# A change to a kernel

A Trainium2 kernel in Tile. Each change is traced through the code before it is run; then its result is given, and at the end why.

## The inputs

From the reference program:

~~~python
kernel_name = 'mk_seq_postln_d1_jaxref_r4_c802eb'
_drawn_inputs = setup_inputs
def setup_inputs(seed: int=0):
    np.random.seed(seed)
    _w = jnp.asarray
    def _L0_attn_setup():
        import jax, jax.numpy as jnp
        import numpy as np
        import math
        D_MODEL = 512
        NUM_HEADS = 16
        HEAD_DIM = D_MODEL // NUM_HEADS
        key = jax.random.key(seed)
        k_x, k_wqkv, k_bqkv, k_wo, k_bo = jax.random.split(key, 5)
        B, S = (2, 512)
        scale = 1.0 / math.sqrt(D_MODEL)
        return {'x': jax.random.normal(k_x, (B, S, D_MODEL), dtype=jnp.float32), 'w_qkv': jax.random.normal(k_wqkv, (3 * D_MODEL, D_MODEL), dtype=jnp.float32) * scale, 'b_qkv': jax.random.normal(k_bqkv, (3 * D_MODEL,), dtype=jnp.float32) * 0.01, 'w_out': jax.random.normal(k_wo, (D_MODEL, D_MODEL), dtype=jnp.float32) * scale, 'b_out': jax.random.normal(k_bo, (D_MODEL,), dtype=jnp.float32) * 0.01}
    _L0_attn_in = _L0_attn_setup()
    def _L0_ffn_setup():
        import jax, jax.numpy as jnp
        import numpy as np
        @jax.custom_vjp
        def ste_sign(x):
            return jnp.sign(x)
        def _ste_fwd(x):
            return (jnp.sign(x), None)
        def _ste_bwd(_, g):
            return (g,)
        ste_sign.defvjp(_ste_fwd, _ste_bwd)
        D_MODEL = 512
        D_HIDDEN = 2048
        key = jax.random.key(seed)
        k_x, k_up, k_dn = jax.random.split(key, 3)
        x = jax.random.normal(k_x, (2, 512, D_MODEL), dtype=jnp.float32)
        up_weight = jax.random.normal(k_up, (D_HIDDEN, D_MODEL), dtype=jnp.float32) * 0.02
        down_weight = jax.random.normal(k_dn, (D_MODEL, D_HIDDEN), dtype=jnp.float32) * 0.02
        up_scale = jnp.ones((D_HIDDEN,), dtype=jnp.float32)
        down_scale = jnp.ones((D_MODEL,), dtype=jnp.float32)
        output_scale = jnp.ones((1,), dtype=jnp.float32)
        return {'x': x, 'up_weight': up_weight, 'down_weight': down_weight, 'up_scale': up_scale, 'down_scale': down_scale, 'output_scale': output_scale}
    _L0_ffn_in = _L0_ffn_setup()
    _d = {'L0_attn_x': _L0_attn_in['x'], 'L0_attn_w_qkv': _L0_attn_in['w_qkv'], 'L0_attn_b_qkv': _L0_attn_in['b_qkv'], 'L0_attn_w_out': _L0_attn_in['w_out'], 'L0_attn_b_out': _L0_attn_in['b_out'], 'L0_ffn_up_weight': _L0_ffn_in['up_weight'], 'L0_ffn_down_weight': _L0_ffn_in['down_weight'], 'L0_ffn_up_scale': _L0_ffn_in['up_scale'], 'L0_ffn_down_scale': _L0_ffn_in['down_scale'], 'L0_ffn_output_scale': _L0_ffn_in['output_scale']}
    _x0 = _d['L0_attn_x']
    _d['L0_attn_x'] = jax.random.normal(jax.random.fold_in(jax.random.key(seed), 1), (2, 1024, 512), dtype=_x0.dtype)
    del _x0
    return _d
def setup_inputs(seed=0):
    import zlib
    import numpy as np
    out = dict(_drawn_inputs(seed))
    spreads = {'L0_ffn_up_scale': (1.0, 0.2), 'L0_ffn_down_scale': (1.0, 0.2)}
    factors = {'L0_attn_b_qkv': 6.112, 'L0_attn_b_out': 6.961}
    for name, (base, spread) in spreads.items():
        noise = np.random.default_rng([zlib.crc32(name.encode()), seed]).standard_normal(out[name].shape)
        drawn = base * np.exp(spread * noise) if base else spread * noise
        out[name] = jnp.asarray(drawn.astype(out[name].dtype))
    for name, factor in factors.items():
        out[name] = (out[name] * factor).astype(out[name].dtype)
    return out
~~~

## The kernel

This version passes the check below.

~~~python
import math
from contextlib import ExitStack
import concourse.bass as bass
import concourse.tile as tile
from concourse import mybir
from concourse.bass import ts
from concourse.masks import make_identity
from concourse._compat import with_exitstack
F32 = mybir.dt.float32
F32R = mybir.dt.float32r
AF = mybir.ActivationFunctionType
ALU = mybir.AluOpType
AX = mybir.AxisListType
PSUM = bass.MemoryType.PSUM
P = 128
EPS = 1e-5
MASKED = -3.0e38
@with_exitstack
def kernel_body(
    ctx: ExitStack,
    tc: tile.TileContext,
    x: bass.AP,
    xT: bass.AP,
    w_qkvT: bass.AP,
    b_qkvP: bass.AP,
    b_v: bass.AP,
    w_outT: bass.AP,
    b_out: bass.AP,
    up_wT: bass.AP,
    down_wT: bass.AP,
    up_scaleP: bass.AP,
    down_scale: bass.AP,
    output_scale: bass.AP,
    out: bass.AP,
    B: int,
    H: int,
):
    nc = tc.nc
    NT, D = x.shape
    F = up_wT.shape[1]
    S = NT // B
    HD = D // H
    NC = D // P
    HPC = P // HD
    NQ = S // P
    NFC = F // P
    TB = 512
    TPB = TB // P
    scale = 1.0 / math.sqrt(HD)
    NU = HPC
    const = ctx.enter_context(tc.tile_pool(name="const", bufs=1))
    ident = const.tile([P, P], F32, tag="ident", name="ident")
    make_identity(nc, ident)
    mask = const.tile([P, P], F32, tag="mask", name="mask")
    nc.gpsimd.memset(mask, 0.0)
    nc.gpsimd.affine_select(
        out=mask,
        in_=mask,
        compare_op=ALU.is_ge,
        fill=MASKED,
        base=0,
        pattern=[[-1, P]],
        channel_multiplier=1,
    )
    epst = const.tile([P, 1], F32, tag="eps", name="epst")
    nc.gpsimd.memset(epst, EPS)
    bqk = const.tile([P, b_qkvP.shape[1]], F32, tag="bqk", name="bqk")
    nc.gpsimd.dma_start(bqk, b_qkvP)
    ups = const.tile([P, NFC], F32, tag="ups", name="ups")
    nc.gpsimd.dma_start(ups, up_scaleP)
    osc = const.tile([P, 1], F32, tag="osc", name="osc")
    nc.gpsimd.dma_start(osc, output_scale.to_broadcast([P, 1]))
    bo = const.tile([P, D], F32, tag="bo", name="bo")
    nc.gpsimd.dma_start(bo, b_out.to_broadcast([P, D]))
    x1 = [const.tile([P, NQ, D], F32, tag=f"x1_{b}", name=f"x1_{b}") for b in range(B)]
    with ExitStack() as c1:
        right = c1.enter_context(ExitStack())
        wp = right.enter_context(tc.tile_pool(name="wqkv", bufs=2, side="right"))
        xp = right.enter_context(tc.tile_pool(name="xT", bufs=1, side="right"))
        hl = right.enter_context(tc.tile_pool(name="halves", bufs=1, side="right"))
        kq = c1.enter_context(tc.tile_pool(name="stacks", bufs=2))
        vp = c1.enter_context(tc.tile_pool(name="v", bufs=2))
        wop = c1.enter_context(tc.tile_pool(name="wout", bufs=1))
        pbuf = c1.enter_context(tc.tile_pool(name="probs", bufs=4))
        ptb = c1.enter_context(tc.tile_pool(name="probsT", bufs=4))
        sm = c1.enter_context(tc.tile_pool(name="small", bufs=6))
        rows = c1.enter_context(tc.tile_pool(name="rows", bufs=1))
        ap = c1.enter_context(tc.tile_pool(name="atT", bufs=1))
        p_sc = c1.enter_context(tc.tile_pool(name="p_sc", bufs=2, space=PSUM))
        p_t = c1.enter_context(tc.tile_pool(name="p_t", bufs=2, space=PSUM))
        p_o = c1.enter_context(tc.tile_pool(name="p_o", bufs=1, space=PSUM))
        p_f = c1.enter_context(tc.tile_pool(name="p_f", bufs=1, space=PSUM))
        load = {"DVE": 0.0, "ACT": 0.0}
        def evict(out, in_, n):
            cost = {"DVE": 60 + n / 0.96, "ACT": 170 + n / 1.2}
            e = min(load, key=lambda k: load[k] + cost[k])
            load[e] += cost[e]
            if e == "DVE":
                nc.vector.tensor_copy(out, in_)
            else:
                nc.scalar.copy(out, in_)
        xts, weights, made = {}, {}, {}
        def load_x(b):
            t = xp.tile([P, NC, S], F32, tag="xT", name=f"xT_{b}")
            for c in range(NC):
                for t0 in range(0, S, TB):
                    nc.sync.dma_start(
                        t[:, c, t0 : t0 + TB], xT[ts(c, P), b * S + t0 : b * S + t0 + TB]
                    )
            xts[b] = t
        def load_w(b, e):
            w = wp.tile([P, NC, 3, P], F32, tag="w", name=f"w_{b}_{e}")
            for n in (1, 0, 2):
                nc.scalar.dma_start(
                    w[:, :, n, :],
                    w_qkvT[:, n * D + e * P : n * D + (e + 1) * P].rearrange(
                        "(c p) f -> p c f", p=P
                    ),
                )
            weights[b, e] = w
        def project(b, e):
            if e == 0:
                load_x(b)
            load_w(b, e)
            xt, w = xts[b], weights.pop((b, e))
            stacks = []
            for n in (1, 0):
                hi = hl.tile([P, S], F32R, tag="hi", name=f"hi_{b}_{e}_{n}")
                lo = hl.tile([P, S], F32R, tag="lo", name=f"lo_{b}_{e}_{n}")
                for t0 in range(0, S, TB):
                    ps = p_f.tile([P, TB], F32, tag="f", name=f"ps_{b}_{e}_{n}_{t0}")
                    for c in range(NC):
                        nc.tensor.matmul(
                            ps,
                            lhsT=w[:, c, n, :],
                            rhs=xt[:, c, t0 : t0 + TB],
                            start=(c == 0),
                            stop=(c == NC - 1),
                        )
                        if c < NC - 1:
                            yield 4
                    full = hl.tile([P, TB], F32, tag="full", name=f"full_{b}_{e}_{n}_{t0}", bufs=2)
                    bias = bqk[:, n * NC + e : n * NC + e + 1]
                    if n == 0:
                        nc.vector.tensor_scalar(full, ps, bias, scale, ALU.add, ALU.mult)
                    else:
                        nc.scalar.activation(full, ps, AF.Identity, bias=bias)
                    h = hi[:, t0 : t0 + TB]
                    nc.gpsimd.tensor_copy(h, full)
                    nc.gpsimd.tensor_tensor(
                        lo[:, t0 : t0 + TB], full, h.bitcast(F32), ALU.subtract
                    )
                    yield 4
                st = kq.tile([P, NU, S], F32R, tag=f"st{n}", name=f"st_{b}_{e}_{n}")
                for g in range(4):
                    half = (hi, lo)[g % 2 if n else g // 2]
                    for u in range(NU):
                        nc.sync.dma_start(
                            st[ts(g, HD), u, :].bitcast(F32), half[ts(u, HD), :].bitcast(F32)
                        )
                stacks.append(st)
            v = vp.tile([P, NQ, P], F32, tag="v", name=f"v_{b}_{e}")
            for t0 in range(0, NQ, 4):
                ps = p_f.tile([P, 4, P], F32, tag="f", name=f"ps_{b}_{e}_v_{t0}")
                for t in range(4):
                    for c in range(NC):
                        nc.tensor.matmul(
                            ps[:, t, :],
                            lhsT=xt[:, c, ts(t0 + t, P)],
                            rhs=w[:, c, 2, :],
                            start=(c == 0),
                            stop=(c == NC - 1),
                        )
                        if (t, c) != (3, NC - 1):
                            yield 1
                evict(v[:, t0 : t0 + 4, :], ps, 4 * P)
                yield 1
            made[b, e] = (stacks[1], stacks[0], v)
        PROJECT = 2 * 2 * NC * 4 + NQ * NC
        wout = wop.tile([P, NC, D], F32, tag="wout", name="wout")
        class Unit:
            def __init__(self, b, e, i, heads):
                self.e, self.i, self.heads = e, i, heads
                self.n = f"{b}_{e}_{i}_{heads[0]}"
                self.N, self.W = (i + 1) * P, 2 * TB // len(heads)
                self.q4, self.k4, self.v = made[b, e]
            def scores(self):
                i, N, W, n, G = self.i, self.N, self.W, self.n, len(self.heads)
                sc = p_sc.tile([P, 2 * TB], F32, tag="sc", name=f"sc_{n}")
                for j, u in enumerate(self.heads):
                    for k0 in range(0, N, TB):
                        k1 = min(k0 + TB, N)
                        nc.tensor.matmul(
                            sc[:, j * W + k0 : j * W + k1],
                            lhsT=self.q4[:, u, ts(i, P)],
                            rhs=self.k4[:, u, k0:k1],
                            start=True,
                            stop=True,
                        )
                        if (j, k1) != (G - 1, N):
                            yield
                sc3 = sc.rearrange("p (g w) -> p g w", g=G)
                nc.vector.tensor_tensor(
                    sc3[:, :, ts(i, P)],
                    sc3[:, :, ts(i, P)],
                    mask[:, None, :].to_broadcast([P, G, P]),
                    ALU.add,
                )
                nm = sm.tile([P, G], F32, tag="nm", name=f"nm_{n}")
                nc.vector.tensor_reduce(nm, sc3[:, :, :N], AX.X, ALU.max, negate=True)
                pr = pbuf.tile([P, 2 * TB], F32, tag="pr", name=f"pr_{n}")
                sums = sm.tile([P, G], F32, tag="sums", name=f"sums_{n}")
                for j in range(G):
                    nc.scalar.activation(
                        pr[:, j * W : j * W + N],
                        sc[:, j * W : j * W + N],
                        AF.Exp,
                        bias=nm[:, j : j + 1],
                        accum_out=sums[:, j : j + 1],
                    )
                nc.vector.reciprocal(sums, sums)
                for j in range(G):
                    nc.gpsimd.tensor_scalar(
                        pr[:, j * W : j * W + N],
                        pr[:, j * W : j * W + N],
                        sums[:, j : j + 1],
                        1.0,
                        ALU.mult,
                        ALU.mult,
                    )
                self.pr = pr
                load["DVE"] += 400 + G * (P + N) / 0.96
                load["ACT"] += G * (390 + N / 1.2)
                yield
            def transposes(self):
                n, W = self.n, self.W
                blocks = [
                    j * W + k * P for j in range(len(self.heads)) for k in range(self.i + 1)
                ]
                pt = self.pt = ptb.tile([P, 8, P], F32, tag="pt", name=f"pt_{n}")
                for g in range(0, len(blocks), 4):
                    some = blocks[g : g + 4]
                    tp = p_t.tile([P, 4, P], F32, tag="tp", name=f"tp_{n}_{g}")
                    for k, at in enumerate(some):
                        nc.tensor.transpose(tp[:, k, :], self.pr[:, at : at + P], ident)
                        if k < len(some) - 1:
                            yield
                    m = len(some)
                    evict(pt[:, g : g + m, :], tp[:, :m, :], m * P)
                    yield
        class Step:
            def __init__(self, b, e, i, groups):
                self.b, self.e, self.i = b, e, i
                self.units = [Unit(b, e, i, g) for g in groups]
                self.cost = 128 * sum(len(g) for g in groups) * (i + 1)
            def values(self):
                b, e, i = self.b, self.e, self.i
                if self.units[0].heads[0] == 0:
                    po[b, e, i] = p_o.tile([P, P], F32, tag="po", name=f"po_{b}_{e}_{i}")
                to, v = po[b, e, i], self.units[0].v
                each = [
                    (u, x.pt, j * (i + 1))
                    for x in self.units
                    for j, u in enumerate(x.heads)
                ]
                for k in range(i + 1):
                    for u, pt, at in each:
                        nc.tensor.matmul(
                            to[ts(u, HD), :],
                            lhsT=v[:, k, ts(u, HD)],
                            rhs=pt[:, at + k, :],
                            start=(k == 0),
                            stop=(k == i),
                        )
                if self.units[-1].heads[-1] == NU - 1:
                    nc.vector.tensor_scalar(
                        atT[b][:, e, ts(i, P)],
                        po.pop((b, e, i)),
                        bqk[:, 2 * NC + e : 2 * NC + e + 1],
                        None,
                        ALU.add,
                    )
                    if e == NC - 1:
                        out_of_heads.append(output(b, i))
        po, atT, out_of_heads, mv = {}, {}, [], {}
        def output(b, i):
            xb = rows.tile([P, D], F32, tag="xb", name=f"xb_{b}_{i}")
            nc.sync.dma_start(xb, x[ts(b * NQ + i, P), :])
            nc.gpsimd.tensor_tensor(xb, xb, bo, ALU.add)
            yield 4
            py = p_f.tile([P, D], F32, tag="f", name=f"py_{b}_{i}")
            for c in range(NC):
                nc.tensor.matmul(
                    py,
                    lhsT=atT[b][:, c, ts(i, P)],
                    rhs=wout[:, c, :],
                    start=(c == 0),
                    stop=(c == NC - 1),
                )
                if c < NC - 1:
                    yield 4
            y = x1[b][:, i, :]
            nc.vector.tensor_tensor(y, py, xb, ALU.add)
            st = sm.tile([P, 6], F32, tag="st", name=f"st_{b}_{i}")
            nc.vector.bn_stats(st, y)
            nc.vector.bn_aggr(mv[b][:, i, :], st)
            if i == NQ - 1:
                m, yb = mv[b], x1[b]
                rs = sm.tile([P, NQ], F32, tag="rs", name=f"rs_{b}")
                nc.scalar.activation(rs, m[:, :, 1], AF.Sqrt, bias=epst)
                nc.vector.reciprocal(rs, rs)
                for t in range(NQ):
                    nc.vector.tensor_scalar(
                        yb[:, t, :],
                        yb[:, t, :],
                        m[:, t, 0:1],
                        rs[:, t : t + 1],
                        ALU.subtract,
                        ALU.mult,
                    )
            yield 4
        chunks = [(b, e) for b in range(B) for e in range(NC)]
        HALVES = {0: [[[0, 1, 2, 3]]], 1: [[[0, 1, 2, 3]]]}
        HALVES |= {i: [[[0, 1]], [[2, 3]]] for i in (2, 3)}
        HALVES |= {i: [[[0], [1]], [[2], [3]]] for i in range(4, NQ)}
        ALL = 128 * NU * NQ * (NQ + 1) / 2
        filler, owed = iter(()), 0.0
        def fill(budget):
            nonlocal owed
            owed += budget
            while owed > 0:
                if out_of_heads:
                    got = next(out_of_heads[0], None)
                    if got is None:
                        out_of_heads.pop(0)
                        continue
                else:
                    got = next(filler, None)
                    if got is None:
                        owed = 0.0
                        return
                owed -= got
        def between(first, second, budget):
            a, z = list(first), list(second)
            n = max(len(a), len(z), 1)
            done = [0, 0]
            for k in range(n):
                for s, gens in enumerate((a, z)):
                    want = (k + 1) * len(gens) // n
                    while done[s] < want:
                        gens[done[s]]()
                        done[s] += 1
                fill(budget / n)
        def products(gen, n):
            return [lambda: next(gen)] * n
        def run(step, before, budget):
            n = max(len(step.units) if step else 0, len(before.units) if before else 0)
            for k in range(n):
                a, z = [], []
                if step and k < len(step.units):
                    u = step.units[k]
                    a = products(u.scores(), len(u.heads) * (1 if u.N <= TB else 2))
                if before and k < len(before.units):
                    u = before.units[k]
                    z = products(u.transposes(), len(u.heads) * (u.i + 1))
                between(a, z, budget / n)
        for got in project(0, 0):
            pass
        nc.sync.dma_start(wout, w_outT.rearrange("(c p) e -> p c e", p=P))
        late = []
        for at, (b, e) in enumerate(chunks):
            if e == 0:
                atT[b] = ap.tile([P, NC, S], F32, tag="atT", name=f"atT_{b}")
                mv[b] = sm.tile([P, NQ, 2], F32, tag=f"mv{b}", name=f"mv_{b}", bufs=1)
            if at + 1 < len(chunks):
                filler = project(*chunks[at + 1])
            if at == 0:
                fill(0.3 * PROJECT)
            steps = [Step(b, e, i, g) for i in range(NQ) for g in HALVES[i]]
            for s in steps:
                run(s, late[-1] if late else None, PROJECT * s.cost / ALL)
                if len(late) == 2:
                    late.pop(0).values()
                late.append(s)
            fill(2 * PROJECT)
            owed = 0.0
        run(None, late[-1], 0)
        for s in late:
            s.values()
        for gen in out_of_heads:
            for got in gen:
                pass
        out_of_heads.clear()
    upp = ctx.enter_context(tc.tile_pool(name="up", bufs=1))
    up = [upp.tile([P, NC, TB], F32R, tag=f"up{g}", name=f"up{g}") for g in range(F // TB)]
    raw = ctx.enter_context(tc.tile_pool(name="raw", bufs=2))
    def load_signs(dst, src):
        w = raw.tile([P, NC, TB], F32, tag="raw", name="raw")
        nc.sync.dma_start(w, src.rearrange("(c p) f -> p c f", p=P))
        nc.scalar.activation(dst, w, AF.Sign)
    for g in range(F // TB):
        load_signs(up[g], up_wT[:, ts(g, TB)])
    dnp = ctx.enter_context(tc.tile_pool(name="down", bufs=1))
    xtp = ctx.enter_context(tc.tile_pool(name="x1T", bufs=2))
    hp = ctx.enter_context(tc.tile_pool(name="hid", bufs=4))
    op = ctx.enter_context(tc.tile_pool(name="outs", bufs=3))
    sm2 = ctx.enter_context(tc.tile_pool(name="small2", bufs=4))
    p_x = ctx.enter_context(tc.tile_pool(name="p_x", bufs=2, space=PSUM))
    p_u = ctx.enter_context(tc.tile_pool(name="p_u", bufs=2, space=PSUM))
    p_d = ctx.enter_context(tc.tile_pool(name="p_d", bufs=1, space=PSUM))
    dsc = dnp.tile([P, D], F32, tag="dsc", name="dsc")
    nc.gpsimd.dma_start(dsc, down_scale.to_broadcast([P, D]))
    NG = NFC // 4
    down = [dnp.tile([P, 4, D], F32R, tag=f"dn{g}", name=f"dn{g}") for g in range(NG)]
    def turn(tb):
        b, t0 = divmod(tb * TPB, NQ)
        hi = xtp.tile([P, NC, TB], F32R, tag="x1H", name=f"x1H_{tb}")
        lo = xtp.tile([P, NC, TB], F32R, tag="x1L", name=f"x1L_{tb}")
        for t in range(TPB):
            tp = p_x.tile([P, NC, P], F32, tag="tp", name=f"tpx_{tb}_{t}")
            for c in range(NC):
                nc.tensor.transpose(tp[:, c, :], x1[b][:, t0 + t, ts(c, P)], ident)
            nc.scalar.copy(hi[:, :, ts(t, P)], tp)
            nc.vector.tensor_tensor(
                lo[:, :, ts(t, P)], tp, hi[:, :, ts(t, P)].bitcast(F32), ALU.subtract
            )
        return hi, lo
    parts = turn(0)
    for g in range(NG):
        load_signs(down[g], down_wT[g * 4 * P : (g + 1) * 4 * P, :])
    BEHIND = 2
    for tb in range(NT // TB):
        b, t0 = divmod(tb * TPB, NQ)
        hi, lo = parts
        pds = [p_d.tile([P, D], F32, tag=f"pd{t}", name=f"pd_{tb}_{t}") for t in range(TPB)]
        hids = {}
        def second(f):
            hh, hl = hids.pop(f)
            for t in range(TPB):
                for n, h in enumerate((hh, hl)):
                    nc.tensor.matmul(
                        pds[t],
                        lhsT=h[:, ts(t, P)],
                        rhs=down[f // 4][:, f % 4, :],
                        start=(f == 0 and n == 0),
                        stop=(f == NFC - 1 and n == 1),
                    )
        for f in range(NFC):
            pu = p_u.tile([P, TB], F32, tag="pu", name=f"pu_{tb}_{f}")
            for c in range(NC):
                for n, xp in enumerate((hi, lo)):
                    nc.tensor.matmul(
                        pu,
                        lhsT=up[f // TPB][:, c, ts(f % TPB, P)],
                        rhs=xp[:, c, :],
                        start=(c == 0 and n == 0),
                        stop=(c == NC - 1 and n == 1),
                    )
            hf = hp.tile([P, TB], F32, tag="hf", name=f"hf_{tb}_{f}")
            nc.scalar.activation(hf, pu, AF.Relu, scale=ups[:, f : f + 1])
            hh = hp.tile([P, TB], F32R, tag="hh", name=f"hh_{tb}_{f}")
            nc.vector.tensor_copy(hh, hf)
            hl = hp.tile([P, TB], F32R, tag="hl", name=f"hl_{tb}_{f}")
            nc.vector.tensor_tensor(hl, hf, hh.bitcast(F32), ALU.subtract)
            hids[f] = hh, hl
            if f >= BEHIND:
                second(f - BEHIND)
        if tb + 1 < NT // TB:
            parts = turn(tb + 1)
        for f in range(NFC - BEHIND, NFC):
            second(f)
        for t in range(TPB):
            y = op.tile([P, D], F32, tag="y", name=f"y_{tb}_{t}")
            nc.vector.scalar_tensor_tensor(y, pds[t], osc, dsc, ALU.mult, ALU.mult)
            nc.gpsimd.tensor_tensor(y, y, x1[b][:, t0 + t, :], ALU.add)
            st = sm2.tile([P, 6], F32, tag="st", name=f"st2_{tb}_{t}")
            nc.vector.bn_stats(st, y)
            m = sm2.tile([P, 2], F32, tag="m", name=f"m2_{tb}_{t}")
            nc.vector.bn_aggr(m, st)
            rs = sm2.tile([P, 1], F32, tag="rs", name=f"rs2_{tb}_{t}")
            nc.scalar.activation(rs, m[:, 1:2], AF.Sqrt, bias=epst)
            nc.vector.reciprocal(rs, rs)
            nc.vector.tensor_scalar(y, y, m[:, 0:1], rs, ALU.subtract, ALU.mult)
            nc.sync.dma_start(out[ts(tb * TPB + t, P), :], y)
def kernel(
    L0_attn_x,
    L0_attn_w_qkv,
    L0_attn_b_qkv,
    L0_attn_w_out,
    L0_attn_b_out,
    L0_ffn_up_weight,
    L0_ffn_down_weight,
    L0_ffn_up_scale,
    L0_ffn_down_scale,
    L0_ffn_output_scale,
):
    import numpy as np
    import concourse.bacc as bacc
    from concourse.bass_utils import run_bass_kernel_spmd
    heads = 16
    x = np.asarray(L0_attn_x)
    B, S, D = x.shape
    x = x.reshape(B * S, D)
    b_qkv, up_scale = np.asarray(L0_attn_b_qkv), np.asarray(L0_ffn_up_scale)
    arrays = {
        "x": x,
        "xT": x.T,
        "w_qkvT": np.asarray(L0_attn_w_qkv).T,
        "b_qkvP": b_qkv.reshape(-1, P).T,
        "b_v": b_qkv[2 * D :].reshape(1, D),
        "w_outT": np.asarray(L0_attn_w_out).T,
        "b_out": np.asarray(L0_attn_b_out).reshape(1, D),
        "up_wT": np.asarray(L0_ffn_up_weight).T,
        "down_wT": np.asarray(L0_ffn_down_weight).T,
        "up_scaleP": up_scale.reshape(-1, P).T,
        "down_scale": np.asarray(L0_ffn_down_scale).reshape(1, D),
        "output_scale": np.asarray(L0_ffn_output_scale).reshape(1, 1),
    }
    arrays = {f"in_{k}": np.ascontiguousarray(a) for k, a in arrays.items()}
    nc = bacc.Bacc("TRN2", target_bir_lowering=False, num_devices=1)
    args = [
        nc.dram_tensor(k, a.shape, mybir.dt.from_np(a.dtype), kind="ExternalInput").ap()
        for k, a in arrays.items()
    ]
    args.append(nc.dram_tensor("out_0", x.shape, F32, kind="ExternalOutput").ap())
    with tile.TileContext(nc) as tc:
        kernel_body(tc, *args, B=B, H=heads)
    r = run_bass_kernel_spmd(nc, [arrays], core_ids=[0])
    return r.results[0]["out_0"].reshape(B, S, D)
~~~

## The check

Each version is built for the chip and then run in the instruction-level simulator with its race detector on. The run must end, and the outputs must be finite and agree with the reference within bounds. A version can fail by a data race, a semaphore race, a deadlock, NaN or inf, wrong values, a read of memory that it has not written, or a refusal by the build. The simulator fills memory that was never written with NaN and refuses most reads of bytes that still belong to an earlier tile. Tile gives a tile its slot at its first write; tiles of one tag take their slots in the order in which the code first writes them, while other ready work may be reordered; a deadlock over slots is found when the kernel is built.

## Change 1, to the kernel above

~~~diff
--- before.py
+++ after.py
@@ -74,6 +74,7 @@
     nc.gpsimd.dma_start(bo, b_out.to_broadcast([P, D]))
     x1 = [const.tile([P, NQ, D], F32, tag=f"x1_{b}", name=f"x1_{b}") for b in range(B)]
     with ExitStack() as c1:
+        c1.enter_context(tc.manual_schedule(engines={mybir.EngineType.PE}))
         right = c1.enter_context(ExitStack())
         wp = right.enter_context(tc.tile_pool(name="wqkv", bufs=2, side="right"))
         xp = right.enter_context(tc.tile_pool(name="xT", bufs=1, side="right"))
@@ -91,6 +92,12 @@
         p_o = c1.enter_context(tc.tile_pool(name="p_o", bufs=1, space=PSUM))
         p_f = c1.enter_context(tc.tile_pool(name="p_f", bufs=1, space=PSUM))
         load = {"DVE": 0.0, "ACT": 0.0}
+        bank = {"held": False}
+        def hold(shape, name):
+            bank["held"] = True
+            return p_f.tile(shape, F32, tag="f", name=name)
+        def drop():
+            bank["held"] = False
         def evict(out, in_, n):
             cost = {"DVE": 60 + n / 0.96, "ACT": 170 + n / 1.2}
             e = min(load, key=lambda k: load[k] + cost[k])
@@ -128,7 +135,7 @@
                 hi = hl.tile([P, S], F32R, tag="hi", name=f"hi_{b}_{e}_{n}")
                 lo = hl.tile([P, S], F32R, tag="lo", name=f"lo_{b}_{e}_{n}")
                 for t0 in range(0, S, TB):
-                    ps = p_f.tile([P, TB], F32, tag="f", name=f"ps_{b}_{e}_{n}_{t0}")
+                    ps = hold([P, TB], f"ps_{b}_{e}_{n}_{t0}")
                     for c in range(NC):
                         nc.tensor.matmul(
                             ps,
@@ -145,6 +152,7 @@
                         nc.vector.tensor_scalar(full, ps, bias, scale, ALU.add, ALU.mult)
                     else:
                         nc.scalar.activation(full, ps, AF.Identity, bias=bias)
+                    drop()
                     h = hi[:, t0 : t0 + TB]
                     nc.gpsimd.tensor_copy(h, full)
                     nc.gpsimd.tensor_tensor(
@@ -161,7 +169,7 @@
                 stacks.append(st)
             v = vp.tile([P, NQ, P], F32, tag="v", name=f"v_{b}_{e}")
             for t0 in range(0, NQ, 4):
-                ps = p_f.tile([P, 4, P], F32, tag="f", name=f"ps_{b}_{e}_v_{t0}")
+                ps = hold([P, 4, P], f"ps_{b}_{e}_v_{t0}")
                 for t in range(4):
                     for c in range(NC):
                         nc.tensor.matmul(
@@ -174,6 +182,7 @@
                         if (t, c) != (3, NC - 1):
                             yield 1
                 evict(v[:, t0 : t0 + 4, :], ps, 4 * P)
+                drop()
                 yield 1
             made[b, e] = (stacks[1], stacks[0], v)
         PROJECT = 2 * 2 * NC * 4 + NQ * NC
@@ -255,6 +264,10 @@
                 self.cost = 128 * sum(len(g) for g in groups) * (i + 1)
             def values(self):
                 b, e, i = self.b, self.e, self.i
+                if b not in atT:
+                    while out_of_heads:
+                        fill(1)
+                    atT[b] = ap.tile([P, NC, S], F32, tag="atT", name=f"atT_{b}")
                 if self.units[0].heads[0] == 0:
                     po[b, e, i] = p_o.tile([P, P], F32, tag="po", name=f"po_{b}_{e}_{i}")
                 to, v = po[b, e, i], self.units[0].v
@@ -288,7 +301,7 @@
             nc.sync.dma_start(xb, x[ts(b * NQ + i, P), :])
             nc.gpsimd.tensor_tensor(xb, xb, bo, ALU.add)
             yield 4
-            py = p_f.tile([P, D], F32, tag="f", name=f"py_{b}_{i}")
+            py = hold([P, D], f"py_{b}_{i}")
             for c in range(NC):
                 nc.tensor.matmul(
                     py,
@@ -301,6 +314,7 @@
                     yield 4
             y = x1[b][:, i, :]
             nc.vector.tensor_tensor(y, py, xb, ALU.add)
+            drop()
             st = sm.tile([P, 6], F32, tag="st", name=f"st_{b}_{i}")
             nc.vector.bn_stats(st, y)
             nc.vector.bn_aggr(mv[b][:, i, :], st)
@@ -325,21 +339,21 @@
         HALVES |= {i: [[[0], [1]], [[2], [3]]] for i in range(4, NQ)}
         ALL = 128 * NU * NQ * (NQ + 1) / 2
         filler, owed = iter(()), 0.0
+        current = None
         def fill(budget):
-            nonlocal owed
+            nonlocal owed, current
             owed += budget
             while owed > 0:
-                if out_of_heads:
-                    got = next(out_of_heads[0], None)
-                    if got is None:
-                        out_of_heads.pop(0)
-                        continue
+                if current is None or not bank["held"]:
+                    current = out_of_heads[0] if out_of_heads else filler
+                got = next(current, None)
+                if got is not None:
+                    owed -= got
+                elif current is filler:
+                    owed = 0.0
+                    return
                 else:
-                    got = next(filler, None)
-                    if got is None:
-                        owed = 0.0
-                        return
-                owed -= got
+                    out_of_heads.pop(0)
         def between(first, second, budget):
             a, z = list(first), list(second)
             n = max(len(a), len(z), 1)
@@ -370,7 +384,6 @@
         late = []
         for at, (b, e) in enumerate(chunks):
             if e == 0:
-                atT[b] = ap.tile([P, NC, S], F32, tag="atT", name=f"atT_{b}")
                 mv[b] = sm.tile([P, NQ, 2], F32, tag=f"mv{b}", name=f"mv_{b}", bufs=1)
             if at + 1 < len(chunks):
                 filler = project(*chunks[at + 1])
~~~

### Trace

1. The hunks, in order.
- `tc.manual_schedule(engines={PE})` is entered first in `c1`, so TensorE follows code order through the attention part.
- `bank`, `hold` and `drop` are added. `hold` creates tag `f` of `p_f` (bufs=1, one bank).
- In `project`, both `ps` tiles come from `hold`, and `drop()` follows the evacuation.
- `values` creates `atT[b]` lazily, after a `while out_of_heads: fill(1)` drain.
- In `output`, `py` comes from `hold`, with `drop()` after the add into `y`.
- `fill` uses a sticky `current`, which changes only when the bank is free.
- The loop no longer creates `atT[b]` at `e == 0`.

2. Names and operands. `current = None` stands in the kernel's body before `def fill`, so `nonlocal owed, current` binds. `values` uses `fill`, `ap` and `out_of_heads` as closures, all bound before the first call. `ap` is still the pool inside `c1`. Tile shapes stay [P,512], [P,4,128] and [P,512] in fp32, 2 KiB each, so one bank. No compute instruction is new. PSUM stays at 4 banks (`sc` 2x2) + 2 + 1 + 1 = 8.

3. With fixed TensorE order, when does a slot cycle arise? It can arise when a tile's first write precedes, in code order, an access of the tile whose slot it needs. If no tag does this, code order itself is a valid order for every dependency. The tags below are tested on that basis.

4. Tag `f`, one slot. Can `output` start `py` while `project` sits at `yield 4` with `ps` half accumulated? Take `c = 0`: `hold` set held True, then a yield. `values` appends an output. The next `fill` sees `current` not None and held True, so `current` stays the project generator. It goes on to c=3, evacuates, calls `drop()`, and yields 4. Only then does `current = out_of_heads[0]` take effect. In reverse, `py` at `yield 4` is held, and `current` is that output. It stays at index 0, since only exhausted generators are popped and appends go to the end. Closed by the `not bank["held"]` test.

5. Can a held generator be lost when `filler` is reassigned? One project yields 2*2*(3*4+4)=64 plus 2*16=32, which is 96 = PROJECT. An output costs 4+12+4=20. Step budgets sum to 96, because the costs sum to 128*4*36 = ALL. The worst chunk is (0,3): project(1,0) at 96, and outputs i=0..6 at 140, total 236. The budget is 96, then 192. At most 140 remains before `fill(2 * PROJECT)`, so it exhausts the filler, and `made[1,0]` is set on that last resume. If the filler ran out earlier and `owed` was zeroed, the remaining outputs still total at most 140. The reassigned `filler` meets held False, so `current` is refreshed.

6. Exhaustion branches. An exhausted output is not `filler`, so `out_of_heads.pop(0)` removes exactly `current`. In chunk (1,3) the exhausted filler gives None and returns. At the tail, `for gen in out_of_heads` runs them singly; any part-run one is first and owns the bank. No interleaving is left.

7. Tag `atT`, one slot. Chunk (1,0) starts with the two late i=7 steps of (0,3). Its step i=0 pops the first half and step i=1 pops the second, which appends output(0,7). The first i=2 step then pops (1,0,0), where `b not in atT` holds. The drain runs: if filler is held, `fill(1)` advances it to `drop()`, then output(0,7) runs to exhaustion and is popped. Negative `owed` only delays this, since each call adds 1. All TensorE reads of `atT[0]` are in code before the first DVE write of `atT[1]`. At b=0 the list is empty and the tile is created at once. `atT[b]` is written for every e and i before output(b,i) reads column block i, because output is appended after e=3's `tensor_scalar`.

8. Tags `st1`, `st0` and `v`, two slots. In chunk c, project(c+1) writes stacks into the slots of c-1. Scores of c-1 all precede chunk c. `v` of c-1 is read by late `values` in the first two steps of chunk c. Could v(c+1) be written before that? The v phase begins after 64 of budget; the first two runs give 96/36 + 96*2/36 = 8. At (0,0) the 0.3 head start of 28.8 meets no earlier v. Order holds.

9. Tags `pr` and `pt`, four slots. In `run`, `pr` tiles live are at most 2 of `before` and 2 of `step`. `pt` tiles live are at most 2 of `late[0]` and 2 of `late[-1]`; the step before was popped and its values emitted. Exactly four at i≥4, which fits.

10. Tags `sc`, `tp`, `po`, `xb`, `hi`, `lo`, `full`, `w` and `xT`. One scores generator and one transposes generator run at a time, each finished by its `products` count (G*1 or G*2 for scores, G*(i+1) for transposes). `po` is popped and evacuated before the next i allocates. `xb` is one slot, but output generators run in series. Project tiles are serial too. x(1) loads in chunk (0,3), after project(0,3) ended. All agree with code order.

11. PSUM flags. In the v phase, `start=(c == 0)` on slice t clears the bits of the whole bank. The Trainium skill's PSUM page says data survive and only open groups suffer; groups t=0..2 are finished by then. Fixed order keeps the groups serial. `to[ts(u, HD), :]` puts each u in its own quadrant, so k=0 starts clear separate regions. `values` has no yield inside the accumulation.

12. Leaving `c1`: the pools close before the manual context, since it was entered first. The later pools and their `p_x`, `p_u` and `p_d` are outside it. Tile still tracks all semaphores by access history; the added context removes no dependency in the printed lines. Its own code is left out.

13. Weighing. No tag shows a first write before an access it must wait for. The riskiest new access is the first write of `atT[1]` in a one-slot pool, closed by `while out_of_heads: fill(1)`; next is `py` against a half-finished `ps`, closed by the held test. The remaining risk is the unprinted scheduling context. The forecast is a pass.

Verdict before the run: it passes the check (chance of passing: 86 in 100).

### Result

The version passed the check.

## Why change 1 passed

A near version deadlocked:

~~~text
DeadlockException: Deadlock detected!
Tile xb_0_1_2875 (needed by I-2876, InstDMACopy from kernel.py::289) is waiting for a slot of tag 'xb' of pool 'rows' (bufs=1); all of that tag's slots are held by xb_0_0_2733.
Tile w_1_2_4281 (needed by I-4282, InstDMACopy from kernel.py::115) is waiting for a slot of tag 'w' of pool 'wqkv' (bufs=2); all of that tag's slots are held by w_1_0_2586, w_1_1_3465.
Tile py_0_0_2770 (needed by I-2771, InstMatmult from kernel.py::294) is waiting for a slot of tag 'f' of pool 'p_f' (bufs=1); all of that tag's slots are held by ps_1_0_1_0_2592.
If the tiles on a line above must be live at the same time, raise bufs= for their tag or give some of them another tag.
[cut]
~~~

From that version to this one (the hunks that bear on the fault; 4 others are left out):

~~~diff
--- before.py
+++ after.py
@@ -93,4 +93,10 @@
         p_f = c1.enter_context(tc.tile_pool(name="p_f", bufs=1, space=PSUM))
         load = {"DVE": 0.0, "ACT": 0.0}
+        bank = {"held": False}
+        def hold(shape, name):
+            bank["held"] = True
+            return p_f.tile(shape, F32, tag="f", name=name)
+        def drop():
+            bank["held"] = False
         def evict(out, in_, n):
             cost = {"DVE": 60 + n / 0.96, "ACT": 170 + n / 1.2}
@@ -130,5 +136,5 @@
                 lo = hl.tile([P, S], F32R, tag="lo", name=f"lo_{b}_{e}_{n}")
                 for t0 in range(0, S, TB):
-                    ps = p_f.tile([P, TB], F32, tag="f", name=f"ps_{b}_{e}_{n}_{t0}")
+                    ps = hold([P, TB], f"ps_{b}_{e}_{n}_{t0}")
                     for c in range(NC):
                         nc.tensor.matmul(
@@ -147,4 +153,5 @@
                     else:
                         nc.scalar.activation(full, ps, AF.Identity, bias=bias)
+                    drop()
                     h = hi[:, t0 : t0 + TB]
                     nc.gpsimd.tensor_copy(h, full)
@@ -290,5 +302,5 @@
             nc.gpsimd.tensor_tensor(xb, xb, bo, ALU.add)
             yield 4
-            py = p_f.tile([P, D], F32, tag="f", name=f"py_{b}_{i}")
+            py = hold([P, D], f"py_{b}_{i}")
             for c in range(NC):
                 nc.tensor.matmul(
@@ -303,4 +315,5 @@
             y = x1[b][:, i, :]
             nc.vector.tensor_tensor(y, py, xb, ALU.add)
+            drop()
             st = sm.tile([P, 6], F32, tag="st", name=f"st_{b}_{i}")
             nc.vector.bn_stats(st, y)
@@ -327,19 +340,19 @@
         ALL = 128 * NU * NQ * (NQ + 1) / 2
         filler, owed = iter(()), 0.0
+        current = None
         def fill(budget):
-            nonlocal owed
+            nonlocal owed, current
             owed += budget
             while owed > 0:
-                if out_of_heads:
-                    got = next(out_of_heads[0], None)
-                    if got is None:
-                        out_of_heads.pop(0)
-                        continue
+                if current is None or not bank["held"]:
+                    current = out_of_heads[0] if out_of_heads else filler
+                got = next(current, None)
+                if got is not None:
+                    owed -= got
+                elif current is filler:
+                    owed = 0.0
+                    return
                 else:
-                    got = next(filler, None)
-                    if got is None:
-                        owed = 0.0
-                        return
-                owed -= got
+                    out_of_heads.pop(0)
         def between(first, second, budget):
             a, z = list(first), list(second)
~~~

The weak point is tag `f` of `p_f`, with one slot for `ps` and `py`, once `manual_schedule` fixes TensorE to code order. Both generators yield inside an accumulation. In the near version, `fill` served `out_of_heads[0]` as soon as the list was non-empty, even with `project(1, 0)` suspended between matmuls. The message names this pair: `py_0_0_2770` waits for the slot of `f`, held by `ps_1_0_1_0_2592`. The remaining matmuls of that `ps` come later in TensorE code order, so neither can proceed.

In this version `hold` sets the flag, and `drop()` clears it after the reading instruction has been emitted. The test `if current is None or not bank["held"]` therefore keeps the started generator until its last matmul and evacuation are in the code, in either direction. The `xb` and `w` lines of the message are likely consequences of the same stall.

The single `atT` slot is a separate place: `while out_of_heads: fill(1)` puts the last reads of `atT[0]` before the first write of `atT[1]`. No printed run isolates that drain. The rule on first-write slots comes from the check's text, the cycle from the message, and the ordering from the code.

On a chip. No chip run of this version is shown, and a pass in the simulator leaves that open.

The trace in hindsight. The forecast was right. Step 4 decided it: it asked about `py` against a half-accumulated `ps` and closed it with the held test, which is the pair in the message. Step 6 is false in "any part-run one is first and owns the bank": an output at its first or final `yield 4` holds nothing. The tail meets only output(1,7), unstarted, since the earlier seven need 7*20 = 140 and the last `fill` alone offers 192. The recounts of 96, 20, 236, 8 and eight banks agree. Step 12 rested on the unprinted scheduling context; the pass settles that doubt for the build and simulator. Step 13 ranked `atT` above the `f` slot, and no shown run tests that ranking.

To carry over. When an engine is pinned to code order and generators share a one-slot PSUM tag, check that no switch between generators can occur from a tile's first matmul until its evacuation is emitted.
